# A change to a kernel

A Trainium2 kernel in raw Bass. Each change is traced through the code before it is run; then its result is given, and at the end why.

## The inputs

From the reference program:

~~~python
kernel_name = 'mk_xattn_ffn_d2_seqx_r4_33d37f'
~~~

The reference program's inputs, by name, type and shape:

~~~text
x: float32 [8, 256, 256]
ctx_1024: float32 [8, 256, 256]
L0_xattn_ln1_w: float32 [256]
L0_xattn_ln1_b: float32 [256]
L0_xattn_ln2_w: float32 [256]
L0_xattn_ln2_b: float32 [256]
L0_xattn_Wq: float32 [256, 1024]
L0_xattn_Wkv: float32 [256, 2048]
L0_xattn_Wo: float32 [1024, 256]
L0_ffn_w_router: float32 [16, 256]
L0_ffn_gate_up_proj: float32 [16, 256, 1024]
L0_ffn_down_proj: float32 [16, 512, 256]
L0_ffn_w_gate: float32 [512, 256]
L0_ffn_w_up: float32 [512, 256]
L0_ffn_w_down: float32 [256, 512]
L1_xattn_Wq: float32 [256, 256]
L1_xattn_bq: float32 [256]
L1_xattn_Wk: float32 [256, 256]
L1_xattn_bk: float32 [256]
L1_xattn_Wv: float32 [256, 256]
L1_xattn_bv: float32 [256]
L1_xattn_Wo: float32 [256, 256]
L1_xattn_bo: float32 [256]
L1_ffn_gate_w: float32 [8, 256]
L1_ffn_w_gate: float32 [8, 1024, 256]
L1_ffn_w_up: float32 [8, 1024, 256]
L1_ffn_w_down: float32 [8, 256, 1024]
~~~

## The kernel

This version passes the check below. Parts that the changes do not touch are left out, as marked.

~~~python
import math
from contextlib import ExitStack
import concourse.bass as bass
from concourse import mybir
F32 = mybir.dt.float32
F32R = mybir.dt.float32r
BF16 = mybir.dt.bfloat16
I32 = mybir.dt.int32
U32 = mybir.dt.uint32
ALU = mybir.AluOpType
ACT = mybir.ActivationFunctionType
AX = mybir.AxisListType
P = 128
EPS = 1e-5
# ... lines 15 to 18 left out
        self.eng, self.sem, self.n = eng, sem, 0
# ... lines 20 to 26 left out
def wait(eng, sem, value):
    if not isinstance(value, int) or value > 0:
        eng.wait_ge(sem, value)
# ... lines 30 to 42 left out
def attend_latents(nc, g, io):
    NB, S, D, KC = g.NB, g.S, g.D, g.KC
    N = 2 * S
    NC = N // P
    DH = 64
    PAIRS, GROUPS = 8, 4
    INNER = PAIRS * P
    QSCALE = 1.0 / DH ** 0.5
    with ExitStack() as ctx:
        def sb(name, shape, dt=F32):
            return ctx.enter_context(nc.sbuf_tensor(name, shape, dt))
        def psum(name, shape):
            return ctx.enter_context(nc.psum_tensor(name, shape, F32))
        def sem(name):
            return ctx.enter_context(nc.semaphore(name))
        ctx_in, lat, xn = sb("a_ctx_in", [P, 2, D]), sb("a_lat", [P, 2, D]), sb("a_xn", [P, 4, D])
        stats, mv, rstd = sb("a_stats", [P, 6, 6]), sb("a_mv", [P, 6, 2]), sb("a_rstd", [P, 6])
        var, tmp, guess = sb("a_var", [P, 4]), sb("a_tmp", [P, 4]), sb("a_guess", [P, 4], I32)
        affine, zeros = sb("a_affine", [P, 4, KC]), sb("a_zeros", [P, D])
        full = sb("a_full", [P, KC, N])
# ... lines 63 to 69 stand in the diff
        q_hh = [sb(f"a_q_hh{i}", [P, 2, S], F32R) for i in range(2)]
        q_l = [sb(f"a_q_l{i}", [P, 2, S], F32R) for i in range(2)]
        halves = [slice(0, DH), slice(DH, P)]
# ... lines 73 to 78 stand in the diff
        o_h, o_l = sb("a_o_h", [P, PAIRS, S], F32R), sb("a_o_l", [P, PAIRS, S], F32R)
        scores = [psum(f"a_s{i}", [P, N]) for i in range(2)]
        turned_p = [psum(f"a_t{i}", [P, NC, P]) for i in range(2)]
        out_p, k_p, v_p = psum("a_out_p", [P, 2, S]), psum("a_k_p", [P, N]), psum("a_v_p", [P, 2, 2 * P])
        q_p = psum("a_q_p", [P, N])
        loaded, const_in, zeroed, stored = sem("a_loaded"), sem("a_const_in"), sem("a_zeroed"), sem("a_stored")
        w_in = [sem(f"a_w_in{i}") for i in range(2)]
        wh_set, w_ready, ident_set, chain = sem("a_wh_set"), sem("a_w_ready"), sem("a_ident_set"), sem("a_chain")
        normed, inputs_turned, filled = sem("a_normed"), sem("a_inputs_turned"), sem("a_filled")
# ... lines 88 to 94 left out
        y_done, added = sem("a_y_done"), sem("a_added")
# ... lines 96 to 105 left out
        with nc.Block() as block:
            @block.sync
            def _(sp):
# ... lines 109 to 133 left out
                for i in range(2, PIECES + OUT_PIECES):
                    load_piece(i)
# ... lines 136 to 144 stand in the diff
                    pool.wait_ge(kvh_set, KC * b + kc + 1)
                    pool.tensor_tensor(kvT_l[bp][:, kc, :], full[:, kc, :], kvT_h[bp][:, kc, :],
                                       ALU.subtract).then_inc(kvl_set, 1)
# ... lines 148 to 163 left out
                def step(b, bp, first, last):
                    for r in range(PAIRS):
                        if r in (5, 6) and last < 2:
                            low_kv(b + 1, 1 - bp, r - 5)
                        if r >= 2:
                            low_o(b, r - 2)
                        elif not first:
                            low_o(b - 1, PAIRS + r - 2)
# ... lines 172 to 226 left out
                def turn(b, r, j):
                    s = PAIRS * b + r
                    pe.wait_ge(exp_set, 4 * s + j + 1)
                    wait(pe, odd_set if j % 2 else even_set, 2 * s + j // 2)
                    for c in range(NC):
                        ins = pe.transpose(turned_p[j % 2][:, c, :], probs[j][:, c * P:(c + 1) * P], g.ident[:, :])
                    ins.then_inc(t_done, 1)
# ... lines 234 to 397 left out
                high_o(NB - 1, PAIRS - 1)
# ... lines 399 to 405 stand in the diff
                    link(dve.tensor_scalar(guess[:, 0:n], guess[:, 0:n], -1, 0x5f3759df, ALU.mult, ALU.add))
                def newton(n, src, dst, half):
# ... lines 408 to 457 left out
                def fill(b, kc):
                    dve.wait_ge(inputs_turned, KC * b + kc + 1)
                    wait(dve, kvl_set, KC * (b - 1) + kc + 1)
                    for which in range(2):
                        at = slice(which * S, (which + 1) * S)
# ... lines 463 to 468 stand in the diff
                        ins = dve.scalar_tensor_tensor(q_l[r % 2][half, h, :], q_p[half, 0:S], QSCALE,
                                                       q_hh[r % 2][half, h, :], ALU.mult, ALU.subtract)
# ... lines 471 to 491 left out
                def set_out(b, r):
# ... lines 493 to 496 left out
                    dve.wait_ge(invT_set, s + 1)
                    dve.tensor_tensor(o_full[r % 4][:, :], out_p[:, 0, :], inverse_T[:, :], ALU.mult).then_inc(o_set, 1)
                def add(b):
                    dve.wait_ge(y_done, b + 1)
                    rows = g.x[:, bass.ds(2 * b, 2), :]
# ... lines 502 to 509 stand in the diff
                        if prev:
# ... lines 511 to 540 left out
                batches(dve, NB, step)
                invert(NB - 1, PAIRS - 1)
# ... lines 543 to 548 stand in the diff
            return [ctx.enter_context(nc.sbuf_tensor(f"{name}_{what}{i}", shape, dt)) for i in range(2)]
        def sem(what):
            return ctx.enter_context(nc.semaphore(f"{name}_{what}"))
        self.g = g
        NT = g.NT
        def of_tiles(what, shape):
            return ctx.enter_context(nc.sbuf_tensor(f"{name}_{what}", shape, F32))
        self.stats, self.mv = of_tiles("stats", [P, NT, 6]), of_tiles("mv", [P, NT, 2])
        self.std, self.rstd, self.tmp = of_tiles("std", [P, NT]), of_tiles("rstd", [P, NT]), of_tiles("tmp", [P, NT])
        self.xn = sb("xn", [P, 2, g.D], F32)
        self.full = sb("full", [P, g.KC, g.S], F32)
        self.have_var, self.have_std, self.normed = sem("have_var"), sem("have_std"), sem("normed")
        self.turned, self.filled = sem("turned"), sem("filled")
        self.high, self.low, self.chain = sem("high"), sem("low"), sem("chain")
# ... lines 563 to 572 left out
    def root(self, act):
        act.wait_ge(self.have_var, 1)
        act.activation(self.std[:, :], self.mv[:, :, 1], ACT.Sqrt, bias=self.g.eps[:, 0:1]).then_inc(self.have_std, 1)
    def apply(self, dve, b, par):
        wait(dve, self.turned, b - 1)
        for t in range(2):
            ins = dve.tensor_scalar(self.xn[par][:, t, :], self.g.x[:, bass.ds(2 * b + t, 1), :],
                                    self.mv[:, bass.ds(2 * b + t, 1), 0:1], self.rstd[:, bass.ds(2 * b + t, 1)],
                                    ALU.subtract, ALU.mult)
        ins.then_inc(self.normed, 1)
    def turn(self, pe, b, par):
        pe.wait_ge(self.normed, b + 1)
        wait(pe, self.filled, b - 1)
        for kc in range(self.g.KC):
            for t in range(2):
                ins = pe.transpose(self.ps[par][:, kc, t * P:(t + 1) * P],
                                   self.xn[par][:, t, kc * P:(kc + 1) * P], self.g.ident[:, :])
        ins.then_inc(self.turned, 1)
    def fill(self, dve, b, par):
        dve.wait_ge(self.turned, b + 1)
        dve.tensor_copy(self.full[par][:, :, :], self.ps[par][:, :, :]).then_inc(self.filled, 1)
    def take_high(self, act, b, par):
        act.wait_ge(self.filled, b + 1)
        act.activation(self.g.xT_h[:, :, bass.ds(b * self.g.S, self.g.S)], self.full[par][:, :, :],
                       ACT.Copy).then_inc(self.high, 1)
    def take_low(self, pool, b, par):
        at = bass.ds(b * self.g.S, self.g.S)
        pool.wait_ge(self.high, b + 1)
        pool.tensor_tensor(self.g.xT_l[:, :, at], self.full[par][:, :, :], self.g.xT_h[:, :, at],
                           ALU.subtract).then_inc(self.low, 1)
def batches(eng, NB, step):
    def body(i, first, last):
# ... lines 605 to 693 stand in the diff
            return ctx.enter_context(nc.sbuf_tensor(name, shape, dt))
        def psum(name, shape):
            return ctx.enter_context(nc.psum_tensor(name, shape, F32))
        def sem(name):
            return ctx.enter_context(nc.semaphore(name))
        top, score = sb("r_top", [P, NT]), sb("r_score", [P, NT])
        order, first = sb("r_order", [P, E]), sb("r_first", [P, NT])
        hot, hot_b = sb("r_hot", [P, NT, E]), sb("r_hot_b", [P, NT, E], BF16)
        before_w, ones_w = sb("r_before_w", [P, P], BF16), sb("r_ones_w", [P, P], BF16)
        within, sums = sb("r_within", [P, NT, E]), [sb(f"r_sums{i}", [P, NT, E]) for i in range(2)]
# ... lines 704 to 712 left out
        rows, rowsT = [sb(f"e_rows{i}", [P, D]) for i in range(AHEAD)], [sb(f"e_rowsT{i}", [P, KC, P]) for i in range(2)]
        w_in, w_out = [sb(f"e_w_in{i}", [P, KC, 2 * F]) for i in range(AHEAD)], [sb(f"e_w_out{i}", [P, FC, D]) for i in range(AHEAD)]
        e_silu, e_hidden = [sb(f"e_silu{i}", [P, FC, P]) for i in range(2)], [sb(f"e_hidden{i}", [P, FC, P]) for i in range(2)]
        result = [sb(f"e_result{i}", [P, D]) for i in range(2)]
        stats, mv = sb("g_stats", [P, TILES, 6]), sb("g_mv", [P, TILES, 2])
# ... lines 718 to 731 stand in the diff
        high, low, summed, added = sem("s_high"), sem("s_low"), sem("s_summed"), sem("s_added")
# ... lines 733 to 737 left out
        stored = [sem(f"e_stored{i}") for i in range(2)]
        routed = [sem(f"g_routed{i}") for i in range(GROUPS)]
        rstd_set, normed = sem("g_rstd_set"), sem("g_normed")
        turned, xh_set, xl_set = sem("g_turned"), sem("g_xh_set"), sem("g_xl_set")
        raw_in, raw_set, wh_set, wl_set = sem("g_raw_in"), sem("g_raw_set"), sem("g_wh_set"), sem("g_wl_set")
# ... lines 743 to 746 left out
        with nc.Block() as block:
            @block.sync
            def _(sp):
                def load_weights(j):
# ... lines 751 to 753 left out
                    sp.dma_start(w_in[q][:, :, :], in_dram[:, bass.ds(expert, 1), :, :]).then_inc(w_in_in[q], 16)
                    wait(sp, e_summed, j - AHEAD + 1)
                    sp.dma_start(w_out[q][:, :, :], out_dram[:, bass.ds(expert, 1), :, :]).then_inc(w_out_in[q], 16)
# ... lines 757 to 764 stand in the diff
                sp.dma_start(g.bias_o[:, :], io["L1_xattn_bo"].partition_broadcast(P)).then_inc(raw_in, 16)
                sp.wait_ge(blocks_set, 1)
                load_weights(0)
                sp.wait_ge(hidden_set, FC * EARLY - 4)
# ... lines 769 to 772 left out
                sp.wait_ge(hidden_set, FC * EARLY)
                load_weights(2)
                for j in range(AHEAD, BLOCKS):
                    load_rows(j)
# ... lines 777 to 782 stand in the diff
                          allow_small_or_imprecise_dtypes=True).then_inc(const_set, 1)
# ... lines 784 to 788 left out
                for t in range(NT):
                    pool.wait_ge(scaled, t + 1)
                    pool.indirect_dma_start(g.rows_in[:, :], bass.IndirectOffsetOnAxis(ap=g.row_of[:, t:t + 1], axis=0),
# ... lines 792 to 798 stand in the diff
                for par in range(2):
                    pool.wait_ge(stored[par], 16 * len(range(par, BLOCKS, 2)))
                for t in range(NT):
                    if t < TILES * EARLY:
                        pool.wait_ge(added, t // TILES + 1)
# ... lines 804 to 809 left out
            def _(pe):
# ... lines 811 to 819 left out
                def down(grp):
                    pe.wait_ge(low, FC * (grp + 1))
                    wait(pe, added, grp)
                    passes = [(h, w, c) for c in range(FC)
                              for h, w in ((hid_h, sw_h), (hid_h, sw_l), (hid_l, sw_h))]
                    for t in range(TILES):
                        for k, (h, w, c) in enumerate(passes):
# ... lines 827 to 837 stand in the diff
                    pe.wait_ge(hot_set, 1)
# ... lines 839 to 861 left out
                def turn_sums(b):
                    pe.wait_ge(normed, b + 1)
                    wait(pe, xl_set, b - 1)
                    for kc in range(KC):
                        for t in range(2):
# ... lines 867 to 875 stand in the diff
                turn_rows(0)
# ... lines 877 to 886 left out
                contract(BLOCKS - 1)
# ... lines 888 to 894 stand in the diff
            @block.scalar
            def _(act):
# ... lines 897 to 904 left out
                def weigh_rows(tiles):
                    for t in tiles:
                        act.activation(g.xn[:, t, :], g.xn[:, t, :], ACT.Copy, scale=score[:, t:t + 1]).then_inc(scaled, 1)
# ... lines 908 to 911 left out
                def apply(b):
# ... lines 913 to 915 left out
                    for t in range(2):
                        i = b % 2 * 2 + t
                        ins = act.activation(xn[b % 2][:, t, :], g.x[:, 2 * b + t, :], ACT.Identity,
                                             bias=shift[grp % 2][:, i:i + 1], scale=rstd[grp % 2][:, i:i + 1])
                    ins.then_inc(normed, 1)
# ... lines 921 to 941 stand in the diff
                    act.activation(e_silu[j % 2][:, :, :], gate_ps[j % 2][:, :].rearrange("p (c t) -> p c t", t=P),
# ... lines 943 to 956 left out
            def _(dve):
# ... lines 958 to 960 left out
                def along(ap, n):
                    return ap.unsqueeze(2).to_broadcast([P, ap.shape[-1], n])
                def running(bufs, at, n):
                    src, k = 0, 1
                    while k < n:
# ... lines 966 to 968 left out
                        src, k = 1 - src, 2 * k
                    return bufs[src]
# ... lines 971 to 979 stand in the diff
                        link(dve.tensor_tensor(hot[:, :, :], hot[:, :, :], along(first[:, :], E), ALU.is_equal))
                        dve.tensor_copy(hot_b[:, :, :], hot[:, :, :]).then_inc(hot_set, 1)
# ... lines 982 to 1004 left out
                    elif part == 4:
                        link(dve.tensor_tensor(past[:, :, :], along(block_start[:, :], E), over(end[:, :], BLOCKS), ALU.is_ge))
                        link(dve.tensor_reduce(block_f[:, :], past[:, :, :], AX.X, ALU.add))
                        link(dve.tensor_scalar(block_f[:, :], block_f[:, :], float(E - 1), None, ALU.min))
# ... lines 1009 to 1017 stand in the diff
                    dve.tensor_tensor(hidden[n % 2][:, :], up_ps[n % 2][:, :], silu[n % 2][:, :], ALU.mult).then_inc(hidden_set, 1)
# ... lines 1019 to 1024 stand in the diff
                        dve.wait_ge(routed[grp], 16 * TILES)
                    for i in range(2):
                        at = slice(grp * TILES + 2 * i, grp * TILES + 2 * i + 2)
                        ins = dve.tensor_tensor(g.x[:, at, :], g.x[:, at, :], sum_ps[i][:, :, :], ALU.add)
                    ins.then_inc(added, 1)
# ... lines 1030 to 1033 left out
                def normalise(grp):
# ... lines 1035 to 1049 left out
                    for _ in range(3):
# ... lines 1051 to 1054 left out
                        src = dst
                    dve.scalar_tensor_tensor(shift[grp % 2][:, :], mv[:, :, 0], -1.0, dst, ALU.mult, ALU.mult).then_inc(rstd_set, 1)
                def low_x(b):
# ... lines 1058 to 1069 stand in the diff
                add(EARLY - 1)
# ... lines 1071 to 1085 left out
                for b in range(NB):
                    low_x(b)
                    grp = b // 2 + 2
                    if b % 2 and grp < GROUPS:
                        if grp == GROUPS - 1:
                            add(grp)
                        normalise(grp)
def attend_context(nc, g, io):
    NB, S, D, KC = g.NB, g.S, g.D, g.KC
    HEADS, DH, PAD = 16, 16, 32
    FOUR, STEPS, PER = 4, 8, P // DH
    with ExitStack() as ctx:
        def sb(name, shape, dt=F32):
            return ctx.enter_context(nc.sbuf_tensor(name, shape, dt))
        def psum(name, shape):
            return ctx.enter_context(nc.psum_tensor(name, shape, F32))
        def sem(name):
            return ctx.enter_context(nc.semaphore(name))
# ... lines 1104 to 1123 left out
        ctx_in, zeroed, chain, mask_set = sem("h_ctx_in"), sem("h_zeroed"), sem("h_chain"), sem("h_mask_set")
# ... lines 1125 to 1131 left out
        y_done, added, biased = sem("h_y_done"), sem("h_added"), sem("h_biased")
# ... lines 1133 to 1135 left out
            def _(sp):
                for b in range(NB):
                    wait(sp, ctxl_set, b)
                    sp.dma_start(ctx_raw[:, :, :], ctx_dram[:, :, b * S:(b + 1) * S]).then_inc(ctx_in, 16)
# ... lines 1140 to 1421 left out
    NB, S, KC, E = g.NB, g.S, g.KC, g.E2
    with ExitStack() as ctx:
        def sem(name):
            return ctx.enter_context(nc.semaphore(name))
        gate = ctx.enter_context(nc.sbuf_tensor("k_gate", [P, KC, E], F32))
        logit_ps = [ctx.enter_context(nc.psum_tensor(f"k_logit{i}", [P, 2, E], F32)) for i in range(2)]
        gate_in, logit_done, logit_set, kept = sem("k_gate_in"), sem("k_logit_done"), sem("k_logit_set"), sem("k_kept")
        stored = sem("k_stored")
        norm = Norm(ctx, nc, g, "k")
# ... lines 1431 to 1433 left out
            def _(sp):
                sp.dma_start(gate[:, :, :], io["L1_ffn_gate_w_T"].rearrange("(c p) e -> p c e", p=P)).then_inc(gate_in, 16)
                sp.dma_start(io["out"].rearrange("b (t p) d -> p (b t) d", p=P), g.x[:, :, :]).then_inc(stored, 16)
                for b in range(NB):
                    sp.wait_ge(kept, b + 1)
                    sp.dma_start(xn_rows[:, b, :, :], g.xn[:, 2 * b:2 * b + 2, :]).then_inc(stored, 16)
                sp.wait_ge(stored, 16 * NB + 16)
            @block.scalar
            def _(act):
                def take_logits(b, par):
                    act.wait_ge(logit_done, b + 1)
                    act.activation(g.logits2[:, :, bass.ds(b, 1), :].rearrange("p t b e -> p t (b e)"),
                                   logit_ps[par][:, :, :], ACT.Copy).then_inc(logit_set, 1)
                def step(b, par, first, last):
                    act.wait_ge(norm.normed, b + 1)
                    act.activation(g.xn[:, bass.ds(2 * b, 2), :], norm.xn[par][:, :, :], ACT.Copy).then_inc(kept, 1)
                    if not first:
                        take_logits(b - 1, 1 - par)
                norm.root(act)
                batches(act, NB, step)
                take_logits(NB - 1, 1)
# ... lines 1455 to 1464 left out
                def step(b, par, first, last):
                    norm.turn(pe, b, par)
                    if not first:
                        route(b - 1, 1 - par)
# ... lines 1469 to 1474 left out
                def fill(b, par):
                    wait(dve, logit_done, b - 1)
                    norm.fill(dve, b, par)
                def step(b, par, first, last):
                    wait(dve, kept, b - 1)
                    norm.apply(dve, b, par)
                    if not first:
                        fill(b - 1, 1 - par)
# ... lines 1483 to 1503 left out
    NB, S, D, KC, E, SLOTS = g.NB, g.S, g.D, g.KC, g.E2, g.SLOTS
    ROWS = NB * E
    CHUNKS = g.I // P
    N = NB * SLOTS
# ... lines 1508 to 1511 left out
        def sb(name, shape, dt=F32):
            return ctx.enter_context(nc.sbuf_tensor(name, shape, dt))
        def psum(name, shape):
            return ctx.enter_context(nc.psum_tensor(name, shape, F32))
        def sem(name):
            return ctx.enter_context(nc.semaphore(name))
# ... lines 1518 to 1527 left out
        rows = sb("n_rows", [P, TILES, D])
        xin_h, xin_l = [sb(f"n_xin_h{i}", [P, KC, N], F32R) for i in range(2)], [sb(f"n_xin_l{i}", [P, KC, N], F32R) for i in range(2)]
        raw = [sb(f"n_raw{i}", [P, W]) for i in range(RAWS)]
# ... lines 1531 to 1536 left out
        sum_ps = [psum(f"n_sum{i}", [P, 2, D]) for i in range(TILES // 2)]
# ... lines 1538 to 1541 left out
        listed, chain = sem("t_listed"), sem("t_chain")
        raw_in = [sem(f"n_raw_in{i}") for i in range(RAWS)]
        wh_set, wl_set, gated, upped = sem("n_wh_set"), sem("n_wl_set"), sem("n_gated"), sem("n_upped")
        silu_set, hidden_set, high, low = sem("n_silu_set"), sem("n_hidden_set"), sem("n_high"), sem("n_low")
# ... lines 1546 to 1550 left out
        def along(ap):
            return ap.unsqueeze(2).to_broadcast([P, 2 * NB, E])
        with nc.Block() as block:
            @block.sync
            def _(sp):
                for c in range(E * CHUNKS):
                    wait(sp, wl_set, c - RAWS + 1)
                    sp.dma_start(raw[c % RAWS][:, :], io["L1_ffn_w"][c // CHUNKS, c % CHUNKS, :, :]
                                 ).then_inc(raw_in[c % RAWS], 16)
# ... lines 1560 to 1596 left out
                def high_w(c):
                    act.wait_ge(raw_in[c % RAWS], 16 * (c // RAWS + 1))
                    wait(act, downed, c - RAWS + 1)
                    act.activation(w_h[c % RAWS][:, :], raw[c % RAWS][:, :], ACT.Copy).then_inc(wh_set, 1)
# ... lines 1601 to 1742 left out
        def _(sp):
            for first, last in runs:
                sp.sem_clear(range(first, last + 1))
def program(nc, io):
    g = Shared()
    g.NB, g.S, g.D = io["x"].shape
    g.KC, g.NT = g.D // P, g.NB * g.S // P
    g.E, _, two_f = io["L0_ffn_gate_up_proj"].shape
    g.F = two_f // 2
    g.BLOCKS = g.NT + g.E - 1
    g.E2, chunks = io["L1_ffn_w"].shape[:2]
    g.I, g.SLOTS = chunks * P, g.S // g.E2 * 2
# ... lines 1755 to 1757 left out
    with ExitStack() as whole:
        def keep(ctx, name, shape, dt=F32):
            return ctx.enter_context(nc.sbuf_tensor(name, shape, dt))
        g.x = keep(whole, "x", [P, g.NT, g.D])
# ... lines 1762 to 1770 stand in the diff
            g.w_l = [keep(ctx, f"w2_l{i}", [P, g.KC, g.D], F32R) for i in range(3)]
            g.out_h = keep(ctx, "out2_h", [P, g.KC, g.D], F32R)
            g.out_l = keep(ctx, "out2_l", [P, g.KC, g.D], F32R)
            g.bias_q, g.bias_k = keep(ctx, "bias_q", [P, g.KC]), keep(ctx, "bias_k", [P, g.KC])
# ... lines 1775 to 1786 stand in the diff
            clear_semaphores(nc)
# ... lines 1788 to 1813 left out
    down = a["L1_ffn_w_down"].reshape(e, d, i // P, P).transpose(0, 2, 3, 1)
# ... lines 1815 to 1822 left out
    arrays, io = {}, {}
    for name, a in lay_out(inputs).items():
        arrays[f"in_{name}"] = a
        io[name] = nc.dram_tensor(f"in_{name}", a.shape, mybir.dt.from_np(a.dtype), kind="ExternalInput").ap()
# ... lines 1827 to 1829 left out
~~~

## The check

Each version is built for the chip and then run in the instruction-level simulator with its race detector on. The run must end, and the outputs must be finite and agree with the reference within bounds. A version can fail by a data race, a semaphore race, a deadlock, NaN or inf, wrong values, a read of memory that it has not written, or a refusal by the build. The simulator fills memory that was never written with NaN and refuses most reads of bytes that still belong to an earlier tile. The race detector takes semaphore waits and drains, with what follows from them, as order. Queue order serves between TensorE's matmuls and transposes, except in the row-tile case below; on another engine it does not order a compute instruction's write after an earlier compute instruction's read, whatever the distance. It also counts as data races, when nothing orders them, two engines on one PSUM bank and 32-partition quadrant, reads included; two matmuls from different row tiles of one tiling mode into one bank and quadrant; and two Pool instructions in which different Q7 cores both read or both write the same 16 partitions, the cores being counted from each operand's start partition. A wait on an engine's compute instruction covers its earlier compute instructions. Most reads of SBUF or PSUM bytes last written under another tensor's name are refused, padding included.

## Change 1, to the kernel above

~~~diff
--- before.py
+++ after.py
@@ -63,7 +63,7 @@
         kvT_h = [sb(f"a_kvT_h{i}", [P, KC, N], F32R) for i in range(2)]
         kvT_l = [sb(f"a_kvT_l{i}", [P, KC, N], F32R) for i in range(2)]
         PIECES, OUT_PIECES = GROUPS, 2
-        raw = [sb(f"a_raw{i}", [P, 3 * KC * N // 2]) for i in range(2)]
+        raw = g.spare
         w_h, w_l = sb("a_w_h", [P, 3, KC, INNER], F32R), sb("a_w_l", [P, 3, KC, INNER], F32R)
         out_h, out_l = sb("a_out_h", [P, PAIRS, D], F32R), sb("a_out_l", [P, PAIRS, D], F32R)
         k_hl = [[sb(f"a_k_hl{i}{h}", [P, N], F32R) for h in range(2)] for i in range(2)]
@@ -73,6 +73,8 @@
         v = [sb(f"a_v{i}", [P, NC, 2 * P]) for i in range(2)]
         probs = [sb(f"a_p{i}", [P, N]) for i in range(4)]
         probsT = [[sb(f"a_pT{i}{h}", [P, NC, S]) for h in range(2)] for i in range(2)]
+        next_stats, next_mv = sb("a_next_stats", [P, 2, 6]), g.mv
+        next_var, next_tmp, next_guess = sb("a_next_var", [P, 2]), sb("a_next_tmp", [P, 2]), sb("a_next_guess", [P, 2], I32)
         negmax, total, inverse = sb("a_negmax", [P, 4]), sb("a_total", [P, 2, 2, 2]), sb("a_inverse", [P, 2, 2, 2])
         inverses = [sb(f"a_inverses{i}", [P, 2, 2, DH]) for i in range(2)]
         inverse_T, o_full = sb("a_inverse_T", [P, S]), [sb(f"a_o{i}", [P, S]) for i in range(4)]
@@ -136,9 +138,15 @@
                 sp.wait_ge(zeroed, 3)
                 sp.dma_start(g.rows_in.rearrange("(j p) d -> p j d", p=P),
                              zeros[:, :].unsqueeze(1).to_broadcast([P, g.BLOCKS, D])).then_inc(stored, 16)
+                sp.wait_ge(w_ready, PIECES + OUT_PIECES)
+                for i, (w, name) in enumerate(zip(g.shared_raw, ("gate", "up"))):
+                    sp.dma_start(w, io[f"L0_ffn_w_{name}_T"].rearrange("(c p) n -> p c n", p=P)).then_inc(stored, 16)
+                down_dram = io["L0_ffn_w_down_T"].rearrange("(i c p) n -> p i c n", i=2, p=P)
+                for i, w in enumerate(g.shared_raw[2:]):
+                    sp.dma_start(w, down_dram[:, i]).then_inc(stored, 16)
                 with sp.Fori(2, NB) as b:
                     load(b)
-                sp.wait_ge(stored, 16)
+                sp.wait_ge(stored, 16 * 5)
             @block.gpsimd
             def _(pool):
                 def low_kv(b, bp, kc):
@@ -399,7 +407,7 @@
             @block.vector
             def _(dve):
                 link = Chain(dve, chain)
-                PARTS = 19
+                PARTS, MEASURES = 19, 9
                 def seed_root(n):
                     link(dve.tensor_scalar(var[:, 0:n], mv[:, 0:4, 1] if n == 4 else mv[:, 4:6, 1], EPS, None, ALU.add))
                     link(dve.tensor_scalar(guess[:, 0:n], var[:, 0:n].bitcast(I32), 1, None, ALU.logical_shift_right))
@@ -463,6 +471,30 @@
                         ins = dve.tensor_scalar(full[:, kc, at], q_p[:, at], affine[:, 2 * which, kc:kc + 1],
                                                 affine[:, 2 * which + 1, kc:kc + 1], ALU.mult, ALU.add)
                     ins.then_inc(filled, 1)
+                def measure(b, part):
+                    at = bass.ds(2 * b, 2)
+                    rstd_of = g.rstd[:, at]
+                    if part == 0:
+                        dve.wait_ge(added, b + 1)
+                        for t in range(2):
+                            ins = dve.bn_stats(next_stats[:, t, :], g.x[:, bass.ds(2 * b + t, 1), :])
+                        link(ins)
+                    elif part == 1:
+                        for t in range(2):
+                            ins = dve.bn_aggr(next_mv[:, bass.ds(2 * b + t, 1), :], next_stats[:, t, :])
+                        link(ins)
+                        link(dve.tensor_scalar(next_var[:, :], next_mv[:, at, 1], EPS, None, ALU.add))
+                    elif part == 2:
+                        link(dve.tensor_scalar(next_guess[:, :], next_var[:, :].bitcast(I32), 1, None, ALU.logical_shift_right))
+                        link(dve.tensor_scalar(next_guess[:, :], next_guess[:, :], -1, 0x5f3759df, ALU.mult, ALU.add))
+                    else:
+                        src = next_guess[:, :].bitcast(F32) if part < 5 else rstd_of
+                        if part % 2:
+                            link(dve.tensor_tensor(next_tmp[:, :], src, src, ALU.mult))
+                            link(dve.tensor_tensor(next_tmp[:, :], next_tmp[:, :], next_var[:, :], ALU.mult))
+                        else:
+                            link(dve.tensor_scalar(next_tmp[:, :], next_tmp[:, :], -0.5, 1.5, ALU.mult, ALU.add))
+                            link(dve.tensor_tensor(rstd_of, src, next_tmp[:, :], ALU.mult))
                 def low_q(b, r):
                     dve.wait_ge(qh_set, PAIRS * b + r + 1)
                     for h, half in enumerate(halves):
@@ -502,8 +534,11 @@
                     dve.tensor_tensor(rows, rows, q_p[:, :].rearrange("p (t d) -> p t d", t=2), ALU.add).then_inc(added, 1)
                 def step(b, bp, first, last):
                     def between(r, j):
-                        if last < 2 and 4 * r + j < PARTS:
-                            prepare(b + 1, 4 * r + j)
+                        if 4 * r + j < PARTS:
+                            if last < 2:
+                                prepare(b + 1, 4 * r + j)
+                        elif not first and 4 * r + j < PARTS + MEASURES:
+                            measure(b - 1, 4 * r + j - PARTS)
                     for r in range(PAIRS):
                         prev, nxt = before(b, r, first), after(b, r, bp, last)
                         maximum(b, r, 0)
@@ -543,6 +578,8 @@
                 set_odd(NB - 1, PAIRS - 1, 3)
                 set_out(NB - 1, PAIRS - 1)
                 add(NB - 1)
+                for part in range(MEASURES):
+                    measure(NB - 1, part)
 class Norm:
     def __init__(self, ctx, nc, g, name):
         def sb(what, shape, dt):
@@ -605,89 +642,13 @@
         step(2 * i, 0, first, 1 if last else 0)
         step(2 * i + 1, 1, False, 2 if last else 0)
     unrolled(eng, NB // 2, body)
-def norm_and_route(nc, g, io):
-    NB, KC, E = g.NB, g.KC, g.E
-    with ExitStack() as ctx:
-        def sem(name):
-            return ctx.enter_context(nc.semaphore(name))
-        router = ctx.enter_context(nc.sbuf_tensor("c_router", [P, KC, E], F32))
-        logit_ps = [ctx.enter_context(nc.psum_tensor(f"c_logit{i}", [P, 2, E], F32)) for i in range(2)]
-        r_in, logit_done, logit_set, kept = sem("c_r_in"), sem("c_logit_done"), sem("c_logit_set"), sem("c_kept")
-        raw = [ctx.enter_context(nc.sbuf_tensor(f"c_raw{i}", w.shape, F32)) for i, w in enumerate(g.shared_h)]
-        raw_in, wh_set, wl_set = [sem(f"c_raw_in{i}") for i in range(3)], sem("c_wh_set"), sem("c_wl_set")
-        norm = Norm(ctx, nc, g, "c")
-        with nc.Block() as block:
-            @block.sync
-            def _(sp):
-                for i, name in enumerate(("gate", "up", "down")):
-                    sp.dma_start(raw[i][:, :, :], io[f"L0_ffn_w_{name}_T"].rearrange("(c p) n -> p c n", p=P)).then_inc(raw_in[i], 16)
-                sp.dma_start(router[:, :, :], io["L0_ffn_w_router_T"].rearrange("(c p) e -> p c e", p=P)).then_inc(r_in, 16)
-            @block.gpsimd
-            def _(pool):
-                for i in range(3):
-                    pool.wait_ge(wh_set, i + 1)
-                    pool.tensor_tensor(g.shared_l[i][:, :, :], raw[i][:, :, :], g.shared_h[i][:, :, :], ALU.subtract).then_inc(wl_set, 1)
-                batches(pool, NB, lambda b, par, first, last: norm.take_low(pool, b, par))
-            @block.scalar
-            def _(act):
-                def keep(b, par):
-                    act.wait_ge(norm.normed, b + 1)
-                    act.activation(g.xn[:, bass.ds(2 * b, 2), :], norm.xn[par][:, :, :], ACT.Copy).then_inc(kept, 1)
-                def take_logits(b, par):
-                    act.wait_ge(logit_done, b + 1)
-                    act.activation(g.logits[:, bass.ds(2 * b, 2), :], logit_ps[par][:, :, :],
-                                   ACT.Copy).then_inc(logit_set, 1)
-                def step(b, par, first, last):
-                    keep(b, par)
-                    if not first:
-                        norm.take_high(act, b - 1, 1 - par)
-                        take_logits(b - 1, 1 - par)
-                for i in range(3):
-                    act.wait_ge(raw_in[i], 16)
-                    act.activation(g.shared_h[i][:, :, :], raw[i][:, :, :], ACT.Copy).then_inc(wh_set, 1)
-                norm.root(act)
-                batches(act, NB, step)
-                norm.take_high(act, NB - 1, 1)
-                take_logits(NB - 1, 1)
-            @block.tensor
-            def _(pe):
-                def route(b, par):
-                    pe.wait_ge(norm.filled, b + 1)
-                    wait(pe, logit_set, b - 1)
-                    for t in range(2):
-                        for kc in range(KC):
-                            ins = pe.matmul(logit_ps[par][:, t, :], norm.full[par][:, kc, t * P:(t + 1) * P],
-                                            router[:, kc, :], start=(kc == 0), stop=(kc == KC - 1))
-                    ins.then_inc(logit_done, 1)
-                def step(b, par, first, last):
-                    norm.turn(pe, b, par)
-                    if not first:
-                        route(b - 1, 1 - par)
-                pe.wait_ge(r_in, 16)
-                batches(pe, NB, step)
-                route(NB - 1, 1)
-            @block.vector
-            def _(dve):
-                link = Chain(dve, norm.chain)
-                def fill(b, par):
-                    wait(dve, norm.low, b - 1)
-                    wait(dve, logit_done, b - 1)
-                    norm.fill(dve, b, par)
-                def step(b, par, first, last):
-                    wait(dve, kept, b - 1)
-                    norm.apply(dve, b, par)
-                    if not first:
-                        fill(b - 1, 1 - par)
-                norm.moments(dve, link)
-                batches(dve, NB, step)
-                fill(NB - 1, 1)
 def run_mixture(nc, g, io):
     NB, S, NT, E, D, KC, F, BLOCKS = g.NB, g.S, g.NT, g.E, g.D, g.KC, g.F, g.BLOCKS
     FC = F // P
     N = 512
     TILES = N // P
     GROUPS = NT // TILES
-    EARLY = 3
+    EARLY = 4
     AHEAD = 3
     with ExitStack() as ctx:
         def sb(name, shape, dt=F32):
@@ -718,14 +679,20 @@
         var, tmp, guess = sb("g_var", [P, TILES]), sb("g_tmp", [P, TILES]), sb("g_guess", [P, TILES], I32)
         rstd, shift = [sb(f"g_rstd{i}", [P, TILES]) for i in range(2)], [sb(f"g_shift{i}", [P, TILES]) for i in range(2)]
         xn = [sb(f"g_xn{i}", [P, 2, D]) for i in range(2)]
-        raw = [sb(f"g_raw{i}", [P, KC, D]) for i in range(4)]
+        raw = [w[:, i * KC * D:(i + 1) * KC * D].rearrange("p (c n) -> p c n", c=KC) for w in g.spare for i in range(2)]
+        router, router_h, router_l = (sb(f"r_router{i}", [P, KC, E], dt) for i, dt in enumerate((F32, F32R, F32R)))
+        SPLITS = [(g.shared_h[i][:, :, :], g.shared_l[i][:, :, :], g.shared_raw[i]) for i in range(2)]
+        SPLITS += [(g.shared_h[2][:, 2 * i:2 * i + 2, :], g.shared_l[2][:, 2 * i:2 * i + 2, :], g.shared_raw[2 + i]) for i in range(2)]
         splits = [(g.w_h[i], g.w_l[i]) for i in range(3)] + [(g.out_h, g.out_l)]
         gate_ps, up_ps = [psum(f"m_gate{i}", [P, N]) for i in range(2)], [psum(f"m_up{i}", [P, N]) for i in range(2)]
         sum_ps = [psum(f"m_sum{i}", [P, 2, D]) for i in range(2)]
         small = [psum(f"m_small{i}", [P, KC, S]) for i in range(2)]
         count_ps, total_ps = (small[0][:, i, :].rearrange("p (t e) -> p t e", e=E) for i in range(2))
+        logits = sum_ps[1][:, 0, :].rearrange("p (t e) -> p t e", e=E)
         rowsT_ps, result_ps = small[0][:, :, 0:P], small[1][:, 0, :]
         const_set, ones_set, hot_set, counted = sem("r_const_set"), sem("r_ones_set"), sem("r_hot_set"), sem("r_counted")
+        r_in, sh_set, sl_set, rh_set, rl_set = sem("r_in"), sem("s_sh_set"), sem("s_sl_set"), sem("r_rh_set"), sem("r_rl_set")
+        x_normed, x_turned, x_high, x_low, logits_done = sem("x_normed"), sem("x_turned"), sem("x_high"), sem("x_low"), sem("r_logits_done")
         top_set, score_set, scaled = sem("r_top_set"), sem("r_score_set"), sem("r_scaled")
         row_set, blocks_set, scattered, chain = sem("r_row_set"), sem("r_blocks_set"), sem("r_scattered"), sem("r_chain")
         gated, upped, silu_set, hidden_set = sem("s_gated"), sem("s_upped"), sem("s_silu_set"), sem("s_hidden_set")
@@ -757,8 +724,10 @@
                 def load_rows(j):
                     wait(sp, rows_turned, j - AHEAD + 1)
                     sp.dma_start(rows[j % AHEAD][:, :], rows_dram[:, j, :]).then_inc(rows_in[j % AHEAD], 16)
+                sp.dma_start(router[:, :, :], io["L0_ffn_w_router_T"].rearrange("(c p) e -> p c e", p=P)).then_inc(r_in, 16)
+                sp.wait_ge(sl_set, 4)
                 for dst, name in zip(raw, ("Wq", "Wk", "Wv", "Wo")):
-                    sp.dma_start(dst[:, :, :], io[f"L1_xattn_{name}_T"].rearrange("(c p) n -> p c n", p=P)).then_inc(raw_in, 16)
+                    sp.dma_start(dst, io[f"L1_xattn_{name}_T"].rearrange("(c p) n -> p c n", p=P)).then_inc(raw_in, 16)
                 sp.dma_start(g.bias_q[:, :], io["L1_xattn_bq"]).then_inc(raw_in, 16)
                 sp.dma_start(g.bias_k[:, :], io["L1_xattn_bk"]).then_inc(raw_in, 16)
                 sp.dma_start(g.bias_v[:, :], io["L1_xattn_bv"].partition_broadcast(P)).then_inc(raw_in, 16)
@@ -777,6 +746,13 @@
                     load_weights(j)
             @block.gpsimd
             def _(pool):
+                for i in range(len(SPLITS)):
+                    high_w, low_w, raw_w = SPLITS[i]
+                    pool.wait_ge(sh_set, i + 1)
+                    pool.tensor_tensor(low_w, raw_w, high_w, ALU.subtract).then_inc(sl_set, 1)
+                    if i == 1:
+                        pool.wait_ge(rh_set, 1)
+                        pool.tensor_tensor(router_l[:, :, :], router[:, :, :], router_h[:, :, :], ALU.subtract).then_inc(rl_set, 1)
                 pool.iota(order[:, :], [[-1, E]], base=E, channel_multiplier=0,
                           allow_small_or_imprecise_dtypes=True).then_inc(const_set, 1)
                 pool.iota(block_start[:, :], [[P, BLOCKS]], base=0, channel_multiplier=0,
@@ -792,7 +768,7 @@
                                             g.xn[:, t, :], None).then_inc(scattered, 16)
                 for n, (high_w, low_w) in enumerate(splits):
                     pool.wait_ge(wh_set, n + 1)
-                    pool.tensor_tensor(low_w[:, :, :], raw[n][:, :, :], high_w[:, :, :], ALU.subtract).then_inc(wl_set, 1)
+                    pool.tensor_tensor(low_w[:, :, :], raw[n], high_w[:, :, :], ALU.subtract).then_inc(wl_set, 1)
                 for j in range(BLOCKS):
                     pool.wait_ge(result_set, j + 1)
                     pool.dma_start(results_dram[:, j, :], result[j % 2][:, :]).then_inc(stored[j % 2], 16)
@@ -827,11 +803,48 @@
                             ins = pe.matmul(sum_ps[t // 2][:, t % 2, :], h[:, c, t * P:(t + 1) * P], w[2][:, c, :],
                                             start=(k == 0), stop=(k == len(passes) - 1))
                     ins.then_inc(summed, 1)
+                def turn_x(b):
+                    pe.wait_ge(x_normed, b + 1)
+                    wait(pe, x_low, b - 1)
+                    for kc in range(KC):
+                        for t in range(2):
+                            ins = pe.transpose(small[b % 2][:, kc, t * P:(t + 1) * P],
+                                               g.xn[:, 2 * b + t, kc * P:(kc + 1) * P], g.ident[:, :])
+                    ins.then_inc(x_turned, 1)
+                def find_logits(b):
+                    pe.wait_ge(x_low, b + 1)
+                    for t in range(2 * b, 2 * b + 2):
+                        at = slice(t * P, (t + 1) * P)
+                        passes = [(x, w, kc) for kc in range(KC)
+                                  for x, w in ((g.xT_h, router_h), (g.xT_h, router_l), (g.xT_l, router_h))]
+                        for k, (x, w, kc) in enumerate(passes):
+                            ins = pe.matmul(logits[:, t, :], x[:, kc, at], w[:, kc, :], start=(k == 0), stop=(k == len(passes) - 1))
+                    if b == NB - 1:
+                        ins.then_inc(logits_done, 1)
                 def shared(n, first):
                     wait(pe, hidden_set, n - 1)
+                    if n % FC == 0 and n // FC * 2 < NB:
+                        pe.wait_ge(x_low, 2 * (n // FC) + 2)
+                    if n == 0:
+                        pe.wait_ge(sl_set, 1)
                     product(gate_ps[n % 2], 0, n, gated)
+                    if n < NB // 2:
+                        if n == 0:
+                            pe.wait_ge(rl_set, 1)
+                        find_logits(2 * n)
+                        if 2 * n + 2 < NB:
+                            turn_x(2 * n + 2)
+                    if n == 0:
+                        pe.wait_ge(sl_set, 2)
                     product(up_ps[n % 2], 1, n, upped)
+                    if n < NB // 2:
+                        find_logits(2 * n + 1)
+                        if 2 * n + 3 < NB:
+                            turn_x(2 * n + 3)
                     if n % FC == 0 and n > first:
+                        if n == FC:
+                            pe.wait_ge(sl_set, 4)
+                            pe.wait_ge(hot_set, 1)
                         down(n // FC - 1)
                 def count():
                     pe.wait_ge(const_set, 3)
@@ -867,9 +880,11 @@
                             ins = pe.transpose(small[b % 2][:, kc, t * P:(t + 1) * P],
                                                xn[b % 2][:, t, kc * P:(kc + 1) * P], g.ident[:, :])
                     ins.then_inc(turned, 1)
+                turn_x(0)
+                turn_x(1)
                 for n in range(FC * EARLY):
                     shared(n, 0)
-                    if n == 0:
+                    if n == FC:
                         count()
                 down(EARLY - 1)
                 pe.wait_ge(row_set, 1)
@@ -888,7 +903,8 @@
                 pe.wait_ge(e_hidden_set, BLOCKS)
                 for n in range(FC * EARLY, FC * GROUPS):
                     shared(n, FC * EARLY)
-                down(GROUPS - 1)
+                if EARLY < GROUPS:
+                    down(GROUPS - 1)
                 pe.wait_ge(result_set, BLOCKS)
                 for b in range(NB):
                     turn_sums(b)
@@ -921,21 +937,38 @@
                 def high_x(b):
                     act.wait_ge(turned, b + 1)
                     act.activation(g.xT_h[:, :, b * S:(b + 1) * S], small[b % 2][:, :, :], ACT.Copy).then_inc(xh_set, 1)
+                def high_w(i):
+                    act.activation(SPLITS[i][0], SPLITS[i][2], ACT.Copy).then_inc(sh_set, 1)
+                def take_high(b):
+                    act.wait_ge(x_turned, b + 1)
+                    act.activation(g.xT_h[:, :, b * S:(b + 1) * S], small[b % 2][:, :, :], ACT.Copy).then_inc(x_high, 1)
+                high_w(0)
+                act.wait_ge(r_in, 16)
+                act.activation(router_h[:, :, :], router[:, :, :], ACT.Copy).then_inc(rh_set, 1)
+                take_high(0)
+                high_w(1)
+                take_high(1)
+                high_w(2)
+                high_w(3)
                 for n in range(FC * EARLY):
                     silu_of(n)
-                    if n == 0:
+                    if 2 * n + 2 < NB:
+                        take_high(2 * n + 2)
+                    if n == 4:
                         act.wait_ge(top_set, 1)
                         act.activation(score[:, :], top[:, :], ACT.Sigmoid).then_inc(score_set, 1)
                     high_of(n)
-                    if n == 0:
+                    if 2 * n + 3 < NB:
+                        take_high(2 * n + 3)
+                    if n == 4:
                         act.wait_ge(score_set, 1)
-                    if n < 4:
-                        weigh_rows(range(n * NT // 4, (n + 1) * NT // 4))
-                    else:
-                        if n == 4:
+                    if n in range(4, 8):
+                        weigh_rows(range((n - 4) * NT // 4, (n - 3) * NT // 4))
+                    elif n >= 8:
+                        if n == 8:
                             act.wait_ge(raw_set, 1)
-                        if n - 4 < len(splits):
-                            act.activation(splits[n - 4][0][:, :, :], raw[n - 4][:, :, :], ACT.Copy).then_inc(wh_set, 1)
+                        if n - 8 < len(splits):
+                            act.activation(splits[n - 8][0][:, :, :], raw[n - 8], ACT.Copy).then_inc(wh_set, 1)
                 for j in range(BLOCKS):
                     act.wait_ge(e_gated, j + 1)
                     wait(act, e_hidden_set, j - 1)
@@ -971,9 +1004,10 @@
                 upto, end = sums[(NT - 1).bit_length() % 2], ends[(E - 1).bit_length() % 2]
                 def route(part):
                     if part == 0:
-                        dve.tensor_reduce(top[:, :], g.logits[:, :, :], AX.X, ALU.max).then_inc(top_set, 1)
+                        dve.wait_ge(logits_done, 1)
+                        dve.tensor_reduce(top[:, :], logits, AX.X, ALU.max).then_inc(top_set, 1)
                         dve.wait_ge(top_set, 1)
-                        link(dve.tensor_tensor(hot[:, :, :], g.logits[:, :, :], along(top[:, :], E), ALU.is_equal))
+                        link(dve.tensor_tensor(hot[:, :, :], logits, along(top[:, :], E), ALU.is_equal))
                         dve.wait_ge(const_set, 3)
                         link(dve.tensor_tensor(hot[:, :, :], hot[:, :, :], over(order[:, :], NT), ALU.mult))
                         link(dve.tensor_reduce(first[:, :], hot[:, :, :], AX.X, ALU.max))
@@ -1009,9 +1043,22 @@
                         dve.tensor_copy(g.block_expert[:, :], block_f[:, :]).then_inc(blocks_set, 1)
                 def scale_queries():
                     dve.wait_ge(raw_in, 16 * 8)
-                    dve.tensor_scalar(raw[0][:, :, :], raw[0][:, :, :], 1.0 / D ** 0.5, None, ALU.mult)
+                    dve.tensor_scalar(raw[0], raw[0], 1.0 / D ** 0.5, None, ALU.mult)
                     dve.tensor_scalar(g.bias_q[:, :], g.bias_q[:, :], 1.0 / D ** 0.5, None, ALU.mult).then_inc(raw_set, 1)
+                def apply(b):
+                    for t in range(2 * b, 2 * b + 2):
+                        ins = dve.tensor_scalar(g.xn[:, t, :], g.x[:, t, :], g.mv[:, t, 0:1], g.rstd[:, t:t + 1],
+                                                ALU.subtract, ALU.mult)
+                    ins.then_inc(x_normed, 1)
+                def take_low(b):
+                    dve.wait_ge(x_high, b + 1)
+                    at = slice(b * S, (b + 1) * S)
+                    dve.tensor_tensor(g.xT_l[:, :, at], small[b % 2][:, :, :], g.xT_h[:, :, at], ALU.subtract).then_inc(x_low, 1)
                 def shared(n):
+                    if 2 * n + 2 < NB:
+                        take_low(2 * n + 2)
+                        if 2 * n + 4 < NB:
+                            apply(2 * n + 4)
                     dve.wait_ge(silu_set, n + 1)
                     dve.wait_ge(upped, n + 1)
                     wait(dve, low, n - 1)
@@ -1019,6 +1066,10 @@
                     dve.wait_ge(high, n + 1)
                     dve.tensor_tensor(hid_l[:, n % FC, :], hidden[n % 2][:, :], hid_h[:, n % FC, :],
                                       ALU.subtract).then_inc(low, 1)
+                    if 2 * n + 3 < NB:
+                        take_low(2 * n + 3)
+                        if 2 * n + 5 < NB:
+                            apply(2 * n + 5)
                 def add(grp):
                     dve.wait_ge(summed, grp + 1)
                     if grp >= EARLY:
@@ -1058,12 +1109,17 @@
                     dve.wait_ge(xh_set, b + 1)
                     at = slice(b * S, (b + 1) * S)
                     dve.tensor_tensor(g.xT_l[:, :, at], small[b % 2][:, :, :], g.xT_h[:, :, at], ALU.subtract).then_inc(xl_set, 1)
-                route(0)
+                for b in range(2):
+                    apply(b)
+                for b in range(2):
+                    take_low(b)
+                for b in range(2, 4):
+                    apply(b)
                 for n in range(FC * EARLY):
                     shared(n)
-                    if n < 4:
-                        route(n + 1)
-                    elif n == 4:
+                    if n in range(3, 8):
+                        route(n - 3)
+                    elif n == 8:
                         scale_queries()
                     if n % FC == 1 and n > FC:
                         add(n // FC - 1)
@@ -1762,9 +1818,15 @@
         g.ident, g.eps = keep(whole, "ident", [P, P]), keep(whole, "eps", [P, 1])
         g.row_of = keep(whole, "row_of", [P, g.NT], U32)
         g.block_expert = keep(whole, "block_expert", [P, g.BLOCKS], I32)
-        attend_latents(nc, g, io)
-        clear_semaphores(nc)
-        with ExitStack() as ctx:
+        g.mv, g.rstd = keep(whole, "mv", [P, g.NT, 2]), keep(whole, "rstd", [P, g.NT])
+        ctx = ExitStack()
+        with ctx:
+            g.spare = [keep(ctx, f"spare{i}", [P, 3 * g.KC * g.S]) for i in range(2)]
+            half = g.KC * g.F
+            g.shared_raw = [w[:, 0:half].rearrange("p (c n) -> p c n", c=g.KC) for w in g.spare]
+            g.shared_raw += [w[:, half:].rearrange("p (c n) -> p c n", c=2) for w in g.spare]
+            attend_latents(nc, g, io)
+            clear_semaphores(nc)
             g.xT_h = keep(ctx, "xT_h", [P, g.KC, g.NB * g.S], F32R)
             g.xT_l = keep(ctx, "xT_l", [P, g.KC, g.NB * g.S], F32R)
             g.w_h = [keep(ctx, f"w2_h{i}", [P, g.KC, g.D], F32R) for i in range(3)]
@@ -1775,12 +1837,9 @@
             g.bias_v, g.bias_o = keep(ctx, "bias_v", [P, g.D]), keep(ctx, "bias_o", [P, g.D])
             with ExitStack() as inner:
                 g.xn = keep(inner, "xn", [P, g.NT, g.D])
-                g.logits = keep(inner, "logits", [P, g.NT, g.E])
                 shapes = ([P, g.KC, g.F], [P, g.KC, g.F], [P, g.F // P, g.D])
                 g.shared_h = [keep(inner, f"shared_h{i}", shape, F32R) for i, shape in enumerate(shapes)]
                 g.shared_l = [keep(inner, f"shared_l{i}", shape, F32R) for i, shape in enumerate(shapes)]
-                norm_and_route(nc, g, io)
-                clear_semaphores(nc)
                 run_mixture(nc, g, io)
                 clear_semaphores(nc)
             attend_context(nc, g, io)
~~~

### Trace

1. The hunks in order.
- Attend `raw`: becomes `g.spare`.
- Attend scratch: `next_*` buffers appear; `next_mv` is `g.mv`.
- Attend SP: four weight DMAs into `g.shared_raw`; `stored` goes to 80.
- Attend DVE: `measure`, its places in `step`, and a tail loop.
- `norm_and_route`: removed; `EARLY` goes from 3 to 4.
- Mixture buffers: `raw` becomes views of `g.spare`; router tensors, `SPLITS`, `logits` in `sum_ps[1]`, and new semaphores.
- Mixture SP and Pool: router load, wait `sl_set` 4, low halves.
- Mixture PE: `turn_x`, `find_logits`, new waits in `shared`, `count` at n = FC, last `down` conditional.
- Mixture ACT: `high_w`, `take_high`, score, weighing and splits moved later.
- Mixture DVE: `apply`, `take_low`, `route` shifted to n = 3..7, `scale_queries` at 8.
- Program: `g.mv`, `g.rstd`, `g.spare`, `g.shared_raw` allocated; `g.logits` removed.

2. Sizes. `S` is 256 and `D` 256, so `KC` = 2: `rows` of two tiles is added to a `q_p` of N = 2S = 512. Old `raw` held 3·2·512/2 = 1536 floats, and the new `spare` holds 3·2·256 = 1536. `half = g.KC * g.F`, and `w[:, half:]` must be 2·D = 512 wide for the `down_dram[:, i]` halves, so F = 512 and FC = 4. The four mixture `raw` views use columns 0..512 and 512..1024 of each spare. These shapes agree.

3. GROUPS. `TILES` = 4 and `GROUPS = NT // TILES`. In the passing code with EARLY = 3, PE calls `down` in the late loop only for n > 12, n % 4 == 0, then `down(GROUPS - 1)`; the printed DVE tail adds only `grp == GROUPS - 1`. The new `route(0)` after n = 3 waits for `logits_done`, set at n = NB/2 - 1. `if EARLY < GROUPS` also points at equality with 4. All of this fits GROUPS = 4, NT = 16, NB = 8, and E = 16 from `logits` covering 256 columns.

4. Do the weight DMAs in attend overwrite a piece still in use? `sp.wait_ge(w_ready, PIECES + OUT_PIECES)` waits for all six. The line that increments `w_ready` is left out. The four DMAs plus the zero fill give 5·16 = 80, matching `stored, 16 * 5`. The full count means landed data. Later, SP waits `sl_set` 4 before overwriting the spares; Pool took each `sh_set` first, so the ACT reads are covered too.

5. `measure(b - 1, ...)` runs at slots 19..27 of 32 and waits `added` b. Part 1 links `bn_aggr` before the variance; parts 3 to 8 alternate square and correct, giving three Newton steps, with `src` from `rstd_of` from part 5 on. The first write of `rstd_of` is part 4, so the first read is after it. Batch NB - 1 is measured at the tail. The body of `Chain` and the behaviour of `bn_stats` on a `[P, 1, D]` input are not visible.

6. Startup of the mixture. PE runs `turn_x(0)`, `turn_x(1)` after DVE `apply(0)`, `apply(1)`. ACT does high_w(0), the router, take_high(0), high_w(1), take_high(1). DVE takes low 0 and 1. PE `shared(0)` needs `x_low` 2, `sl_set` 1, then `rl_set` 1; Pool makes the last two in the order low 0, low 1, router low. No cycle.
At n = 0, PE does `turn_x(2)`, needing `x_normed` 3 (DVE applied 2 and 3) and `x_low` 1. ACT takes high 2 after `silu_of(0)`, and DVE takes low 2 before `hidden`. `turn_x(3)` follows the up product. The middle trip n = 2 yields x_low 7 and 8. At n = 3 PE's `find_logits(7)` waits 8, already coming. `logits_done` then releases `route(0)`. No deadlock.

7. Banks. `turn_x(b)` waits `x_low` b - 1, which covers both readers of `small[b % 2]`, since `take_low` waits `x_high`. `count` writes `small[0]` after `find_logits(7)` waited `x_low` 8. `logits` shares the bank of `sum_ps[1]`: each tile's accumulation completes before the next start flag, and the Trainium skill's PSUM page says such a flag clears bits and not data. `down(0)` at n = 4 waits `hot_set`, set after both DVE reads of `logits`. This closes.

8. In-place weighing. ACT scales `g.xn` from n = 4. PE reads of `g.xn` ended by `x_turned` 8, which ACT waited for in `take_high(7)` at n = 2. `apply` writes precede those through `x_normed`. Closed.

9. The effect of EARLY = 4 on the adds. DVE early loop, n = 0..15: `if n % FC == 1 and n > FC: add(n // FC - 1)` gives add(0) at 5, add(1) at 9, add(2) at 13. Then `add(EARLY - 1)` is add(3). PE does down(0), (1), (2) at n = 4, 8, 12, and `down(EARLY - 1)` = down(3). The late PE `down(GROUPS - 1)` is guarded off. So each group is summed once and added once so far.

10. Is the late DVE add guarded too? The tail is not in any hunk:
`grp = b // 2 + 2`
`if b % 2 and grp < GROUPS:`
`if grp == GROUPS - 1: add(grp)`
At b = 1, grp = 2: no add. At b = 3, grp = 3 = GROUPS - 1: `add(3)` is called a second time. `dve.wait_ge(summed, grp + 1)` asks 4, which already holds. `if grp >= EARLY` is 3 >= 4, false, so the wait on `routed[3]` is skipped. Tiles 12..15 of `g.x` are then read and written again, with `sum_ps` still holding group 3's output.

11. What else touches tiles 12..15 then? Pool has `if t < TILES * EARLY: pool.wait_ge(added, t // TILES + 1)`. TILES·EARLY is now 16, so tiles 12..15 wait `added` 4, reached at the first add(3). Pool's gather of the expert results for them, counted by `routed`, may start at that point. It is issued after `stored`, around the time of the DVE tail. Its own line is left out, but `routed[grp]` at 16·TILES and the old late wait before group 3's add show that it updates `g.x`. With EARLY = 3, that wait ordered the DVE add after the DMAs. Now nothing printed orders the second add(3) against them. `normalise` may wait `routed` for its own group, but `normalise(3)` comes after this add, and `normalise(2)` would cover only group 2; the Trainium skill's DMA page says that DMAs are not ordered by queue, only by full completion counts. The accesses conflict.

12. If a left-out wait happened to order them, the sum would still be counted twice for the last four tiles, giving finite wrong values through the rest of the layer.

13. Space: mixture loses 8 KiB of `raw` and gains 12 KiB of spare, and `attend_context` also carries 12 KiB. The totals cannot be formed from the printed lines.

14. Ranking. The repeated add(3) is certain from the printed tail. Its lost `routed[3]` wait makes it meet Pool's accumulating gather unordered, so the race detector should speak before values are compared. Wrong values stand second. The handovers of `small` and `sum_ps` are sound. The forecast is a data race on `g.x` tiles 12..15.

Verdict before the run: it fails with a data race (chance of passing: 7 in 100).

### Result

The version failed with a data race.

~~~text
RaceCondition: Single-core race (core 0)
READ(x) without proper synchronization with prior op WRITE(x) that updates g_routed3 to 16, but this READ only waited on g_routed3 >= 0. The prior op is SDMA packets on SWDGE queue 0 (qPoolDynamic) engines 0,1,2,3,4,5,6,7,8,9,10,11,12,13,14,15 (#59 on engine 0).
Prior Instruction I-10621 :  PL DMACopy out=[dt.float32@x_set+3072:[[4096, 128], [1, 256]]] in=[dt.float32@rows_out_set:[[256, 3968], [1, 256]], dt.uint32@row_of_set+12:[[16, 128], [1, 1]], R[Pool_last_index_10619]] queue=qPoolDynamic mode=Copy oob_is_err=True cce_op=AluOpType.add single_packet=False ant_dge_precooked=False  update:S[g_routed3]+=16
Current Instruction I-13112 : DVE TensorTensor wait:S[s_summed]>=4 out=[dt.float32@x_set+3072:[[4096, 128], [1, 512]]] in=[dt.float32@x_set+3072:[[4096, 128], [1, 512]], dt.float32@m_sum0_set:[[512, 128], [1, 512]]] op=AluOpType.add 
~~~

## Trying a fix

Steps 10 and 11 found it. The DVE TensorTensor waiting `s_summed` >= 4 and reading `m_sum0_set` is the repeated `add(3)`. Offset 3072 starts tile 12, which the accumulating DMA updates; its `g_routed3` count of 16 is not waited for. The tail must skip this add but keep that handover.

~~~diff
--- before.py
+++ after.py
@@ -1144,6 +1144,8 @@
                     grp = b // 2 + 2
                     if b % 2 and grp < GROUPS:
-                        if grp == GROUPS - 1:
+                        if grp >= EARLY:
                             add(grp)
+                        else:
+                            dve.wait_ge(routed[grp], 16 * TILES)
                         normalise(grp)
 def attend_context(nc, g, io):
~~~

With `EARLY` = 4 the tail no longer repeats `add(3)`, and each group is added once. The wait for `routed[grp]` at 64 puts all four row updates before `normalise(grp)`, even if its left-out body lacks that wait. Pool issues those updates after `added` 4, so no cycle appears. The risk is a second fault in left-out lines, the SBUF total, or another handover that the first race hid. Chance of passing: 84 in 100.

The patched version passed the check.

The run confirms that the patched version passes the check; it was not run on a chip. The patch cures the fault and gives up no part of the change. Its `else` wait is insurance against the left-out body of `normalise`; no run tested it alone, so its need is not proven. "Pool issues those updates after `added` 4" holds for group 3; `added, t // TILES + 1` asks 3 for group 2.

## Why change 1 failed

The Trainium skill's DMA page gives the rule: only the full completion count shows landed data, and an accumulating DMA beside another access of the same bytes can lose writes. Before the change, `EARLY = 3` made the tail's add the only one of group 3 and made it wait. A chip would be harmed: additions can be lost, and by the code the shared sum enters tiles 12 to 15 twice even under a kind schedule (not run).

The trace in hindsight. The forecast was right. Step 10 decided it, by running the tail, which is in no hunk, at b = 3; step 11 named the opposing accesses. Step 11 inferred from left-out lines that Pool's DMA updates `g.x`; the message settles that. Step 12's double count is the second effect of the same call; it was not run by itself, and the patched version lacks it, since the tail add no longer runs. Steps 4, 5 and 13 left open the `w_ready` increments, the `Chain` body with `bn_stats`, and the space total. The build reached simulation, so space was no obstacle, and the patched version passed with all of them in place.

To carry over. When a constant that splits work between an early and a late phase changes, run every branch of both phases at the new value, including those outside the diff. Check both that each accumulation still occurs exactly once and that waits guarded by the same constant still occur where they are needed.
